# A change to a kernel

A Trainium2 kernel in raw Bass. Each change is traced through the code before it is run; then its result is given, and at the end why.

## The inputs

From the reference program:

~~~python
kernel_name = 'mk_gnn_preln_d4_gnn_r32_7f8534'
~~~

The reference program's inputs, by name, type and shape:

~~~text
x: float32 [3125, 256]
src: int32 [50000]
dst: int32 [50000]
edge_weight: float32 [50000]
L0_gnn_eps: float32 [1]
L0_gnn_W1: float32 [256, 256]
L0_gnn_b1: float32 [256]
L0_gnn_g1: float32 [256]
L0_gnn_be1: float32 [256]
L0_gnn_W2: float32 [256, 256]
L0_gnn_b2: float32 [256]
L0_gnn_g2: float32 [256]
L0_gnn_be2: float32 [256]
L1_gnn_W1: float32 [256, 256]
L1_gnn_b1: float32 [256]
L1_gnn_W2: float32 [512, 256]
L1_gnn_b2: float32 [256]
L1_gnn_Wl: float32 [512, 256]
L1_gnn_bl: float32 [256]
L1_gnn_root_idx: int32 [128]
L2_gnn_W: float32 [256, 256]
L2_gnn_b: float32 [256]
L3_gnn_W1: float32 [256, 1024]
L3_gnn_att_src1: float32 [4, 256]
L3_gnn_att_dst1: float32 [4, 256]
L3_gnn_b1: float32 [1024]
L3_gnn_gn_w: float32 [1024]
L3_gnn_gn_b: float32 [1024]
L3_gnn_gn_ms: float32 [1024]
L3_gnn_W2: float32 [1024, 256]
L3_gnn_att_src2: float32 [1, 256]
L3_gnn_att_dst2: float32 [1, 256]
L3_gnn_b2: float32 [256]
~~~

## The kernel

This version passes the check below. Parts that the changes do not touch are left out, as marked.

~~~python
from contextlib import ExitStack
import concourse.bass as bass
from concourse import mybir
ALU = mybir.AluOpType
ACT = mybir.ActivationFunctionType
F32 = mybir.dt.float32
BF16 = mybir.dt.bfloat16
I32 = mybir.dt.int32
U32 = mybir.dt.uint32
U16 = mybir.dt.uint16
AX_X = mybir.AxisListType.X
N = 3125
Q = 125
NB = N // Q
D = 256
KT = D // 128
E = 50000
EC = E // Q
HEADS = 4
WIDE = HEADS * D
CT = WIDE // 128
ROWS = NB * 128
SC = 8
NSC = EC // SC
EA = 4
ECC = EC // EA
ZQ = 4
ZR = 10
MG = 4
NMG = EC // MG
ROW = 3200
TRASH = ROWS * ROW
HALF = [(0, 13), (13, 12)]
COLS = [nj * Q for j0, nj in HALF]
CHUNKS = [[(0, 4 * Q), (4 * Q, 4 * Q), (8 * Q, 4 * Q), (12 * Q, Q)], [(0, 4 * Q), (4 * Q, 4 * Q), (8 * Q, 4 * Q)]]
MGROUPS = [[(0, 4), (4, 4), (8, 4), (12, 1)], [(0, 4), (4, 4), (8, 4)]]
PAIRS_OF = [[(b, min(2, nj - b)) for b in range(0, nj, 2)] for j0, nj in HALF]
SIZES = [4, 4, 4, 4, 4, 2, 2, 1]
PG = [(sum(SIZES[:g]), SIZES[g]) for g in range(len(SIZES))]
PARTS = 5
PB = NB // PARTS
PW = PB * Q
LCHUNKS = [(0, 3 * Q), (3 * Q, 2 * Q)]
PUNITS = [(g, part) for g in range(len(SIZES)) for part in range(PARTS)]
def slots_of(units):
    slot, width, count, prior = [], [], [], []
# ... lines 47 to 61 left out
SLOT, WIDTH, COUNT, PRIOR, USES = slots_of(PUNITS)
LAYERS = 6
TS = 3
CS = 3
STEPS = 2 * HEADS
LCR = 6
HCR = 6
TR = 4
YR = 6
LATER = 2
LN_EPS = 1e-5
BN_EPS = 1e-5
ROUND = 12582912.0
CREDIT = 2
class Chain:
    def __init__(self, eng, sem):
        self.eng, self.sem, self.n, self.iv, self.per = eng, sem, 0, None, 0
    def value(self):
        return self.n if self.iv is None else self.iv * self.per + self.n
    def mark(self, ins):
        self.n += 1
        ins.then_inc(self.sem, 1)
    def join(self, but=0):
        self.eng.wait_ge(self.sem, self.value() - but)
    def __call__(self, ins):
        self.mark(ins)
        self.join()
    def loop(self, trips, per):
        with self.eng.Fori(0, trips) as iv:
            n0 = self.n
            self.iv, self.per = iv, per
            yield iv
            assert self.n - n0 == per, (self.n - n0, per)
        self.iv = None
        self.n = n0 + per * trips
def gnn_stack(nc, x, src, dst, edge_weight, eps0, W01, b01, g01, be01, W02, b02, g02, be02,
              W11, b11, W12, b12, Wl1, bl1, root_idx, W2, b2, W31, as31, ad31, b31, gnw, gnb, gnms,
              W32, as32, ad32, b32, out):
    with ExitStack() as ctx:
        sems = {}
        def S(name):
            if name not in sems:
                sems[name] = ctx.enter_context(nc.semaphore(name))
            return sems[name]
        def sb(name, shape, dt=F32):
            return ctx.enter_context(nc.sbuf_tensor(name, shape, dt))
        pairs = nc.dram_tensor("pairs", (TRASH + 2 * SC * 128, 2), F32, kind="Internal").ap()
        wt_d = nc.dram_tensor("wt_d", (NB, 128, N), F32, kind="Internal").ap()
        ct_d = nc.dram_tensor("ct_d", (NB, 128, N), U16, kind="Internal").ap()
        uv_d = [nc.dram_tensor(f"uv{s}_d", (HEADS + 1, 2, COLS[s]), F32, kind="Internal").ap() for s in range(2)]
        WCH = [(h0 * Q + o, w) for h, (h0, nh) in enumerate(HALF) for o, w in CHUNKS[h]]
        wide_d = [nc.dram_tensor(f"wide{c}_d", (128, CT, w), F32, kind="Internal").ap() for c, (o, w) in enumerate(WCH)]
        den_d = [[nc.dram_tensor(f"den{a}{h}_d", (128, COLS[h] - 4 * Q), F32, kind="Internal").ap() for h in range(2)]
                 for a in range(2)]
        x_d = nc.dram_tensor("x_d", (Q, NB * D), F32, kind="Internal").ap()
        pair_rows = pairs[0:TRASH, :].rearrange("(i p c) t -> i p c t", p=128, c=ROW)
        X = sb("X", [128, NB, D])
        H = sb("H", [128, NB, D])
        B = sb("B", [128, NB * D])
        Fb = sb("Fb", [128, KT * N])
        R = sb("R", [128, 4 * N])
        PT = sb("PT", [128, 4 * 4 * Q])
        Bn = B[:, :].rearrange("p (j f) -> p j f", f=D)
        F = Fb[:, :].rearrange("p (k n) -> p k n", k=KT)
        G = R[:, 0:2 * N].rearrange("p (k n) -> p k n", k=KT)
        Xf, Hf = [t[:, :, :].rearrange("p j f -> p (j f)") for t in (X, H)]
        LW = COLS[0]
        HW = LW // 2 + 1
        def pair_rows_at(i):
            s, m = SLOT[i], 2 * WIDTH[i]
            return R[:, s * 4 * PW:(s + WIDTH[i]) * 4 * PW].rearrange("p (m n t) -> p m n t", m=m, t=2)
        WSTF = [R[:, 16 * PW:20 * PW], B[:, 2816:2816 + 4 * PW]]
        CSTF = [PT[:, 0:2 * PW], B[:, 0:2 * PW]]
        def stage_at(i):
            s, h = divmod(SLOT[i], 2)
            w = WSTF[s][:, h * 2 * PW:(h + WIDTH[i]) * 2 * PW]
            c = CSTF[s][:, h * PW:(h + WIDTH[i]) * PW].bitcast(U16)
            return w.rearrange("p (b c) -> p b c", b=PB), c.rearrange("p (b c) -> p b c", b=PB)
        aggL = R[:, 0:2 * LW].rearrange("p (k c) -> p k c", k=KT)
        C16 = [R[:, 2 * LW + s * HW:2 * LW + (s + 1) * HW].bitcast(U16) for s in range(CS)]
        TL = [R[:, 2 * N + s * LW:2 * N + (s + 1) * LW] for s in range(TS)]
# ... lines 143 to 146 left out
        LC = [R[:, TR * LW + s * HW:TR * LW + (s + 1) * HW].bitcast(U16) for s in range(LCR)]
        TT = [R[:, s * LW:(s + 1) * LW] for s in range(TR)]
        UV = [[t[:, 0:2 * LW], t[:, 2 * LW:2 * N]] for t in (Hf, B)]
        LCH = [B[:, s * HW:(s + 1) * HW].bitcast(U16) for s in range(HCR)]
# ... lines 151 to 159 left out
        NYC = len(CHUNKS[0]) + len(CHUNKS[1])
# ... lines 161 to 190 left out
        asc = sb("asc", [128, 3, HEADS * NB])
        asb = sb("asb", [128, 3, NB])
        mcol = sb("mcol", [128, 2, HALF[0][1]])
        uvc = sb("uvc", [128, 2 * HALF[0][1]])
        dcol = sb("dcol", [128, HALF[0][1]])
        degp = sb("degp", [128, PARTS, NB])
        rootp = sb("rootp", [128, KT, 7])
        idxn = sb("idxn", [128, 7])
        kb = sb("kb", [128, 4, HEADS + 1])
        idx_i = sb("idx_i", [128, 1], I32)
        trash = sb("trash", [128, 2, SC])
        trash_i = sb("trash_i", [128, 2 * SC], I32)
        span = sb("span", [128, 4])
        S0 = 2816 + 4 * PW
        spans = B[:, S0:S0 + 4 * ECC]
        touch = B[:, S0 + 4 * ECC:S0 + 8 * ECC].rearrange("p (k t) -> p k t", k=4)
        landed = PT[:, 800:800 + NMG]
        rwait = B[:, S0 + 8 * ECC:S0 + 10 * ECC].rearrange("p (k t) -> p k t", k=2).bitcast(I32)
        CW = EA * Q
        src_i = Fb[0:ECC, 0:CW].bitcast(I32)
        dst_i = Fb[0:ECC, CW:2 * CW].bitcast(I32)
        wgt_c = Fb[0:ECC, 2 * CW:3 * CW]
        key_c = Fb[0:ECC, 3 * CW:4 * CW]
        e1 = Fb[0:ECC, 4 * CW:5 * CW]
        e2 = Fb[0:ECC, 5 * CW:6 * CW]
        eblk = Fb[0:ECC, 6 * CW:7 * CW]
        key = Fb[0:Q, 7 * CW:7 * CW + EC]
        wgt = Fb[0:Q, 7 * CW + EC:7 * CW + 2 * EC]
        keyd = Fb[0:Q, 7 * CW + 2 * EC:7 * CW + 3 * EC]
        vals = Fb[0:Q, 7 * CW + 3 * EC:7 * CW + 5 * EC].bitcast(BF16).rearrange("p (c t) -> p c t", t=4)
        key_u = w31[:, 0, 0:EC].bitcast(U32)
        val = w31[:, 1, 0:2 * EC].rearrange("p (c t) -> p c t", t=2)
        bmax = sb("bmax", [128, 1])
        bmin = sb("bmin", [128, 1])
        bminf = PT[:, 900:900 + NMG]
        tnum = PT[:, 1000:1000 + NMG]
        rsel = PT[:, 0:len(PG) * NMG].rearrange("p (g t) -> p g t", g=len(PG))
        rneedf = sb("rneedf", [128, len(PG)])
        rneed = sb("rneed", [128, len(PG)], I32)
        later = sb("later", [128, 2, SC])
        keyf = sb("keyf", [128, 2, SC])
        e1f, e2f = [Fb[0:Q, k * CW:k * CW + EC] for k in (4, 5)]
        bneed = sb("bneed", [128, NMG], I32)
        M0 = 2 * N
        W = SC * Q
        TRI = R[0:Q, M0:M0 + CW]
        TW = [R[0:Q, M0 + CW + i * (W // 2):M0 + CW + (i + 1) * (W // 2)].bitcast(BF16) for i in range(SC)]
        att1 = [B[:, 0:WIDE], B[:, WIDE:2 * WIDE]]
        att2 = [B[:, 2 * WIDE:2 * WIDE + D], B[:, 2 * WIDE + D:2 * WIDE + 2 * D]]
        att_junk = B[:, 2 * WIDE + 2 * D:2 * WIDE + 3 * D]
        ps = ctx.enter_context(nc.psum_tensor("ps", [128, 8, 512], F32))
        block = ctx.enter_context(nc.Block())
        NCH = [(n0, min(4 * Q, N - n0)) for n0 in range(0, N, 4 * Q)]
        JP = [(j, min(2, NB - j)) for j in range(0, NB, 2)]
        CB = [(j, min(4, NB - j)) for j in range(0, NB, 4)]
        NE = HALF[0][1]
        CBE = [(j, min(4, NE - j)) for j in range(0, NE, 4)]
        CBL = [(j, min(4, NB - j)) for j in range(NE, NB, 4)]
        QG = [(k, j, nj) for j, nj in CBL for k in range(KT)]
        EARLY = [(j, half) for j in range(NE) for half in range(2)]
        LATE = [(j, half) for half in range(2) for j in range(NE, NB)]
        ES = 3
        HE = [len(EARLY[i::ES]) if i < ES else 0 for i in range(HCR)]
        EB = [t.bitcast(U16) for t in (Fb[:, 2 * LW:2 * LW + HW], wB[:, 0:HW], R[:, TR * LW + LCR * HW:TR * LW + (LCR + 1) * HW])]
        macc0 = [PT[:, 0:LW], wA[:, 0:COLS[1]]]
        FE = wA[:, COLS[1]:COLS[1] + KT * 4 * Q].rearrange("p (k n) -> p k n", k=KT)
        EARLY_S = {13: 0, 15: 1, 17: 2, 18: 3}
        EARLY_MAX = {}
        for j in range(14, NB):
            n0 = sum(len(v) for v in EARLY_MAX.values())
            EARLY_MAX[j] = range(n0, n0 + 1)
        BESIDE = sum(len(v) for v in EARLY_MAX.values())
        XAT = {LCR + 7 + 2 * i: (i * 5 * D, (i + 1) * 5 * D) for i in range(NB // 5)}
        GT = (STEPS - 2) // 2 * KT
        WS = 3
        WSLOT = [(c % WS) * CT * 4 * Q for c in range(len(WCH))]
        WBLK = [n0 // Q for n0, nn in WCH] + [NB]
        NL0, NTR = 4 * len(PUNITS), PB * len(PUNITS)
        def items(k):
            layer, h = divmod(k, 2)
            if layer:
                return [("out", b0, nb) for b0, nb in PAIRS_OF[h]]
            nc_ = len(CHUNKS[h])
            seq = []
            for c in range(nc_ + 1):
                if c < nc_:
                    seq += [("mid", c, co) for co in range(KT)]
                if c:
                    seq += [("bn", b0, nb) for b0, nb in PAIRS_OF[h] if 4 * (c - 1) <= b0 < 4 * c]
            return seq
        AUX = [("w2T", None)] + [("root1", None), ("rootr1", None)]
        PLAN = [[[] for j in range(NB)] for k in range(LAYERS + 1)]
        PLAN[0][NB - 1] = [1]
        PLAN[1][0] = [2]
        for k in range(LAYERS):
            at = 1 if k + 1 < 4 else 2
            for it in items(k):
                AUX.append((it, k))
                PLAN[k + 1][min(at, NB - 1)].append(len(AUX) - 1)
                at += 1
            if k == 1:
                AUX.append(("rootr2", None))
                PLAN[2][at].append(len(AUX) - 1)
            if k == 3:
                AUX.append(("norms", None))
                PLAN[4][10].append(len(AUX) - 1)
            if k == 4:
                for n, (g_, kk) in enumerate([(g_, kk) for g_ in range(3) for kk in range(KT)] + [(3, KT)]):
                    AUX.append((("turn", g_, kk), None))
                    PLAN[5][11 + n].append(len(AUX) - 1)
        NORMS = [it for it, kk in AUX].index("norms")
        TURNED = {it[1]: i for i, (it, kk) in enumerate(AUX) if it[0] == "turn"}
        NAUX = len(AUX)
        MID = {}
        for a_, (it, k) in enumerate(AUX):
            if it[0] == "mid":
                MID[(k, it[1], it[2])] = len(MID)
        FIRST = [min(i for i, (it, kk) in enumerate(AUX) if kk == k) for k in range(LAYERS)]
        LAST = [max(i for i, (it, kk) in enumerate(AUX) if kk == k) for k in range(LAYERS)]
        EVA = [sum(4 if i % 2 == 0 else 3 for i in range(k)) for k in range(LAYERS + 1)]
        EVD = [3 * k for k in range(LAYERS + 1)]
        vsq = asb[:, 0, 0:KT * HEADS].rearrange("p (k h) -> p k h", k=KT)
        vsb = asb[:, 1, 0:CT]
        HW_SEQ = []
        for g_ in range(len(CB) + 1):
            if g_ < len(CB):
                HW_SEQ += [("turn", g_, k) for k in range(KT)]
            if g_:
                j, nj = CB[g_ - 1]
                HW_SEQ += [("mul", g_ - 1, b) for b in range(j, j + nj, 2)]
        def hw_blocks(g, b):
            j, nj = CB[g]
            return min(2, j + nj - b)
        HT = PT[:, :].rearrange("p (s k n) -> p s k n", s=2, k=KT)
        bst1 = st[:, 0:KT * 2 * PARTS, :].rearrange("p (k m) s -> p k m s", k=KT)
        base, total = {}, 0
        for stage_name, groups in (("hw", len(HW_SEQ)), ("y2", KT * len(NCH)), ("l0", len(JP)),
                                   ("h5", len(QG)), ("z3", NB)):
            base[stage_name] = total
            total += groups
        def bank_of(f, c):
            return (f * 3 + c, 0) if c < 3 else (6, f * Q)
        def ev_acts(k):
            return 4 if k % 2 == 0 else 3
        def results(k):
            half = k % 2
            if k >= STEPS:
                return 1 + len(PAIRS_OF[half])
            return 1 + 3 * len(CHUNKS[half]) + (len(MGROUPS[half]) + 1 if k < STEPS - 2 else 0)
        PRE = [len(MGROUPS[0]) + 1, len(MGROUPS[1]) + 1]
# ... lines 341 to 343 left out
        YN = STEPS // 2 * KT * NYC
        def yn(k, c, co):
            return (k // 2) * KT * NYC + (k % 2) * KT * len(CHUNKS[0]) + c * KT + co
        DPE = STEPS - 2
        DQ = [(1, 0, 2 * Q), (1, 1, 0)]
        def first_of(p):
            return len(MGROUPS[p % 2]) + 1 if p < STEPS - 2 else 0
        def sum_count(q):
            k, j = divmod(q, NB)
            return (NB // 2 if j % 2 else NB - NB // 2) * k + j // 2
        denQ = PT[:, LW:LW + 3 * Q]
        def den_span(k):
            return (0, 0) if k < DPE else (0, COLS[k % 2])
        def den_adds(q):
            k, j = divmod(q, NB)
            return sum(NB for i in range(k) if den_span(i)[1]) + (j if k < STEPS + 2 and den_span(k)[1] else 0)
        EVS = [7, 6]
        ev0 = [sum(EVS[i % 2] for i in range(k)) for k in range(STEPS + 3)]
        LAND = 4
        PART = [(0, 112), (112, Q)]
        ZREG = 64
        ORDER = [MG - 1, 1, 2, 0]
        LNP = [(0, 0, NB), (1, 0, NB)] + [(l,) + HALF[h] for l in (2, 3) for h in range(2)]
        LNAT = 9
        WLOADS = 25
        def lnpart(l, half):
            return l if l < 2 else 2 * l - 2 + half
        NCHH = [(HALF[h][0] * Q + o, w) for h in range(2) for o, w in CHUNKS[h]]
        colb = sb("colb", [128, 2 * KT])
        @block.sync
        def _(sp):
# ... lines 375 to 450 left out
            def lc_load(r, j, half):
                sp.dma_start(LC[r % LCR][:, 0:COLS[half]], ct_d[j, :, HALF[half][0] * Q:HALF[half][0] * Q + COLS[half]])\
                    .then_inc(S(f"lc_in{r % LCR}"), 16)
            def uv_rows(n, row, half, set_):
                nj = HALF[half][1]
                sp.wait_ge(S("uvr_made"), n + 1)
                sp.dma_start(uv_d[half][row].rearrange("t (j q) -> (t j) q", q=Q), uvr[0:2 * nj, :])\
                    .then_inc(S("uv_out"), 16)
                sp.wait_ge(S("uv_out"), 16 * (n + 1))
                sp.dma_start(UV[set_][half], uv_d[half][row].rearrange("t c -> (t c)").partition_broadcast(128))\
                    .then_inc(S(f"uv_in{half}"), 16)
            def y_store(k, c, co):
                n = yn(k, c, co)
                c += k % 2 * len(CHUNKS[0])
                o, w = WCH[c]
                sp.wait_ge(S("y_made"), n + 1)
                sp.dma_start(wide_d[c][:, (k // 2) * KT + co, :], yT[:, n % YR, 0:w]).then_inc(S(f"y_out{n % YR}"), 16)
            def result_out(p, i):
                y0 = first_of(p) + 1 + len(CHUNKS[p % 2])
                if y0 <= i < y0 + 2 * len(CHUNKS[p % 2]):
                    y_store(p, (i - y0) // KT, (i - y0) % KT)
                if p < STEPS - 2 and i == first_of(p) - 1:
                    uv_rows(p + 2, p // 2 + 1, p % 2, 0)
# ... lines 474 to 477 left out
            for r in range(LCR, len(LATE)):
                sp.wait_ge(S("l3_max"), len(EARLY) + r - LCR + 1)
                lc_load(r, *LATE[r])
            uv_rows(0, 0, 0, 0)
# ... lines 482 to 502 left out
            def stores_done(n):
                for s in range(YR):
                    sp.wait_ge(S(f"y_out{s}"), 16 * len(range(s, n, YR)))
            def wide_load(c):
                n0, nn = WCH[c]
                sp.dma_start(R[:, WSLOT[c]:WSLOT[c] + CT * nn], wide_d[c].rearrange("p t n -> p (t n)"))\
                    .then_inc(S(f"wide_in{c % WS}"), 16)
# ... lines 510 to 542 left out
        def _(pool):
# ... lines 544 to 562 left out
            def first_two(k):
                pool.wait_ge(S(f"first_two{k % LAND}"), 32 * (k // LAND + 1))
            def last_two(k):
                pool.wait_ge(S(f"last_two{k % LAND}"), 32 * (k // LAND + 1))
# ... lines 567 to 605 left out
            pool.wait_ge(S("aux_pe"), LAST[3] + 1)
            for r, (j, half) in enumerate(EARLY):
                if r >= ES:
                    pool.wait_ge(S("l3_max"), r - ES + 1)
                pool.dma_start(EB[r % ES][:, 0:COLS[half]], ct_d[j, :, HALF[half][0] * Q:HALF[half][0] * Q + COLS[half]])\
                    .then_inc(S(f"hc_in{r % ES}"), 16)
            def hc_load(r):
                half = r % 2
                pool.dma_start(LCH[r % HCR][:, 0:COLS[half]],
                             ct_d[r // 2, :, HALF[half][0] * Q:HALF[half][0] * Q + COLS[half]])\
                    .then_inc(S(f"hc_in{r % HCR}"), 16)
# ... lines 617 to 629 left out
            def den_back(p, a):
                w = COLS[p % 2]
                pool.wait_ge(S(f"den_sum{a}"), 16 * sum_count((p + 1) * NB + a))
                if a == 0:
                    pool.wait_ge(S("aux_full"), aux0[p - 1] + first_of(p - 1) + 1 if p else sum(PRE))
                    pool.dma_start(PT[:, 4 * Q:w], den_d[0][p % 2]).then_inc(S("den_back"), 16)
                    return
                pool.wait_ge(S("den_back"), 32 * p + 16)
                pool.dma_start(PT[:, 4 * Q:w], den_d[1][p % 2], accum_op=ALU.add).then_inc(S("den_back"), 16)
# ... lines 639 to 654 left out
        def _(pe):
            mm = nc.tensor.matmul
            def ring_wait(name, n):
                if n >= 4 or (n == 0 and base[name]):
                    pe.wait_ge(S("ring_ev"), base[name] + max(n - 3, 0))
            def features_group(n, node_major, k, j, nj):
                for m in range(nj):
                    last = tr(ps[:, n % 4, m * Q:(m + 1) * Q], node_major[0:Q, j + m, k * 128:(k + 1) * 128],
                              ident[0:Q, 0:Q])
                last.then_inc(S("ring_pe"), 1)
            def feature_product(name, w, inp, ready=None):
                n = 0
                for m, (n0, nn) in enumerate(NCH):
                    if ready:
                        pe.wait_ge(S(ready), KT * (m + 1))
                    for c in range(KT):
                        ring_wait(name, n)
                        for k in range(KT):
                            last = mm(ps[:, n % 4, 0:nn], w[:, k, c * 128:(c + 1) * 128], inp[:, k, n0:n0 + nn],
                                      start=k == 0, stop=k == KT - 1)
                        last.then_inc(S("ring_pe"), 1)
                        n += 1
            def to_nodes(name, feat, ready):
                for n, (j, nj) in enumerate(JP):
                    pe.wait_ge(S(ready), KT * ((j + nj - 1) // 4 + 1))
                    ring_wait(name, n)
                    for m in range(nj):
                        for k in range(KT):
                            last = tr(ps[0:Q, n % 4, m * D + k * 128:m * D + (k + 1) * 128],
                                      feat[:, k, (j + m) * Q:(j + m + 1) * Q], ident[:, :])
                    last.then_inc(S("ring_pe"), 1)
# ... lines 686 to 703 left out
            def key_rows(t):
                if t >= 2:
                    pe.wait_ge(S("same_made"), SC * (t - 1))
                for c in range(SC):
                    k = key[:, t * SC + c:t * SC + c + 1]
                    last = tr(ps[0:Q, (t % 2) * 2 + c // 4, c % 4 * Q:(c % 4 + 1) * Q], k.to_broadcast([Q, Q]),
                              ident[0:Q, 0:Q])
                last.then_inc(S("rows_made"), 1)
            def sums(t):
                if t >= 2:
                    pe.wait_ge(S("merged"), t - 1)
                for c0 in range(SC):
                    pe.wait_ge(S("same_made"), SC * t + c0 + 1)
                    for c in range(c0, c0 // MG * MG + MG):
                        last = mm(ps[0:Q, 4 + t % 2, c * 4:(c + 1) * 4], TW[c0][:, c * Q:(c + 1) * Q],
                                  vals[:, t * SC + c0, :], start=c0 == 0 and c == 0, stop=c0 == c, skip_group_check=True)
                    last.then_inc(S("same_used"), 1)
# ... lines 721 to 911 left out
            def score_columns(j0, nj):
                for j in range(j0, j0 + nj):
                    for k in range(KT):
                        last = mm(ps[0:Q, 6, j * 2 * HEADS:(j + 1) * 2 * HEADS], F[:, k, j * Q:(j + 1) * Q],
                                  va[:, k, :], start=k == 0, stop=k == KT - 1)
                return last
# ... lines 918 to 931 left out
            def aux_bank(a, two, first):
                n = a - 1 if two and not first else a
                if n > 0:
                    pe.wait_ge(S("aux_free"), n)
                return 6 + a % 2 if two else 7
            def max_columns(half, g, bank, acc=macc):
                b0, nb = MGROUPS[half][g]
                for b in range(nb):
                    last = tr(ps[0:Q, bank, b * Q:(b + 1) * Q],
                                               acc[half][0:Q, (b0 + b) * Q:(b0 + b + 1) * Q], ident[0:Q, 0:Q])
                last.then_inc(S("aux_full"), 1)
            def uv_columns(n, half, bank):
                nj = HALF[half][1]
                pe.wait_ge(S("uv_made"), n + 1)
                tr(ps[0:2 * nj, bank, 0:Q], uvc[0:Q, 0:2 * nj], ident[0:Q, 0:Q])\
                    .then_inc(S("aux_full"), 1)
            def prelude_first(a0, sem, n, n0, acc):
                for g in range(len(MGROUPS[0])):
                    bank = aux_bank(a0 + g, True, g == 0)
                    if g == 0:
                        pe.wait_ge(S(sem), n)
                    max_columns(0, g, bank, acc)
                uv_columns(n0, 0, aux_bank(a0 + PRE[0] - 1, True, False))
            def prelude_second(a0, sem, n, n0, acc, i):
                if not 0 <= i < PRE[1]:
                    return
                bank = aux_bank(a0 + PRE[0] + i, False, False)
                if i == 0:
                    pe.wait_ge(S(sem), n)
                if i < PRE[1] - 1:
                    max_columns(1, i, bank, acc)
                else:
                    uv_columns(n0 + 1, 1, bank)
            def den_columns(p, bank):
                j0, nj = HALF[p % 2]
# ... lines 967 to 980 left out
            def den_row(p, c, bank):
                o, w = CHUNKS[p % 2][c]
                if c == 0:
                    pe.wait_ge(S("den_inverted"), p + 1)
                for b in range(o // Q, (o + w) // Q):
                    last = tr(ps[:, bank, b * Q - o:(b + 1) * Q - o], dcol[0:Q, b:b + 1].to_broadcast([Q, 128]),
                              ident[0:Q, 0:Q])
                last.then_inc(S("aux_full"), 1)
            def project(p, c, co, bank):
                o, w = CHUNKS[p % 2][c]
                if c == 0 and co == 0:
                    pe.wait_ge(S("agg_ev"), ev0[p + 1])
                m = (p // 2) * D + co * 128
                for f in range(KT):
                    last = mm(ps[:, bank, 0:w], w31[:, f, m:m + 128], aggT[0][:, f, o:o + w], start=f == 0, stop=f == KT - 1)
                last.then_inc(S("aux_full"), 1)
# ... lines 997 to 1014 left out
            def unit(q, rows):
# ... lines 1016 to 1037 left out
                last.then_inc(S("l3_pe"), 1)
            prelude_first(0, "l3_max", len(EARLY) + len(LATE) // 2, 0, macc0)
            for q in range(STEPS * NB):
                unit(q, Bn)
# ... lines 1042 to 1049 left out
            def wide_block(n, slot, b, t0, t1):
                for t in range(t0, t1):
                    last = mm(ps[0:Q, n % 4, 0:D + 2], slot[:, t, b * Q:(b + 1) * Q], w32[:, t, :], start=t == 0, stop=False)
                if t1 == CT:
                    mm(ps[0:Q, n % 4, 0:D], ones[0:1, 0:Q], bcs[0:1, 4, :], start=False, stop=True).then_inc(S("ring_pe"), 1)
            n = 0
            for c, (n0, nn) in enumerate(WCH):
                slot = R[:, WSLOT[c]:WSLOT[c] + CT * nn].rearrange("p (t n) -> p t n", t=CT)
                if c == 0:
# ... lines 1059 to 1069 left out
            def out_pair(p, n, bank):
                b0, nb = PAIRS_OF[p % 2][n]
                if n == 0:
                    pe.wait_ge(S("agg_ev"), ev0[p + 1])
                for m in range(nb):
                    for f in range(KT):
                        last = tr(ps[0:Q, bank, m * D + f * 128:m * D + (f + 1) * 128],
                                                   aggT[1][:, f, (b0 + m) * Q:(b0 + m + 1) * Q], ident[:, :])
                last.then_inc(S("aux_full"), 1)
            def out_result(p, i, two=False):
                if not 0 <= i < results(p):
                    return
                bank = aux_bank(aux0[p] + i, two, i == 0)
                if i == 0:
                    den_columns(p, bank)
                else:
                    out_pair(p, i - 1, bank)
# ... lines 1087 to 1096 left out
        def _(act):
# ... lines 1098 to 1101 left out
            def normalise(l, half, dst):
                p = lnpart(l, half)
                act.wait_ge(S("ln_var"), p + 1)
                j0, nj = LNP[p][1:]
                a(lns[0:Q, 4, j0:j0 + nj], lns[0:Q, 3, j0:j0 + nj], ACT.Sqrt).then_inc(S("ln_std"), 1)
                act.wait_ge(S("ln_aff"), p + 1)
                for j in range(j0, j0 + nj):
                    a(dst[0:Q, j, :], X[0:Q, j, :], ACT.Relu,
                      scale=lns[0:Q, 4, j:j + 1], bias=lns[0:Q, 5, j:j + 1]).then_inc(S("ln_done"), 1)
# ... lines 1111 to 1123 left out
            def plane_store(i):
                g, part = PUNITS[i]
                j0, nb = PG[g]
                wst, cst = stage_at(i)
                act.wait_ge(S("tr_ev"), PB * (i + 1))
                bb = part * PB
                act.dma_start(wt_d[bb:bb + PB, :, j0 * Q:(j0 + nb) * Q].rearrange("b p c -> p b c"),
                              wst[:, :, 0:nb * Q]).then_inc(S(f"planes_st{SLOT[i]}"), 16)
                with nc.allow_non_contiguous_dma(reason="columns of a block"):
                    act.dma_start(ct_d[bb:bb + PB, :, j0 * Q:(j0 + nb) * Q].rearrange("b p c -> p b c"),
                                  cst[:, :, 0:nb * Q]).then_inc(S(f"planes_st{SLOT[i]}"), 16)
# ... lines 1135 to 1148 left out
            def normalise_features(bn, src_, buf):
                act.wait_ge(S(bn + "_var"), 1)
                a(aff[:, 1, 0:KT], aff[:, 0, 0:KT], ACT.Sqrt).then_inc(S(bn + "_std"), 1)
                act.wait_ge(S(bn + "_aff"), 1)
                for n0, nn in NCH:
                    for c in range(KT):
                        a(buf[:, c, n0:n0 + nn], src_[:, c, n0:n0 + nn], ACT.Relu, scale=aff[:, 2, c:c + 1],
                          bias=aff[:, 3, c:c + 1]).then_inc(S(bn + "_done"), 1)
            def batch_norm(y, bn, buf, bias):
                n = 0
                for n0, nn in NCH:
                    for c in range(KT):
                        act.wait_ge(S("ring_pe"), base[y] + n + 1)
                        a(buf[:, c, n0:n0 + nn], ps[:, n % 4, 0:nn], ACT.Identity, bias=cols[:, bias, c:c + 1])\
                            .then_inc(S("ring_ev"), 1)
                        n += 1
                normalise_features(bn, buf, buf)
# ... lines 1166 to 1213 left out
            def exp_unit(q):
                k, j = divmod(q, NB)
                w = COLS[k % 2]
                act.wait_ge(S("l3_a"), q + 1)
                t = TT[q % TR][0:Q, 0:w]
                s2 = asc[0:Q, 2, (k // 2) * NB + j:(k // 2) * NB + j + 1] if k < STEPS else asb[0:Q, 2, j:j + 1]
                a(t, t, ACT.Exp, bias=s2).then_inc(S("l3_exp"), 1)
# ... lines 1221 to 1244 left out
            act.wait_ge(S("gn_aff"), 1)
            def wide_normalise(c, n0, nn):
                act.wait_ge(S(f"wide_in{c % WS}"), 16 * (c // WS + 1))
                slot = R[:, WSLOT[c]:WSLOT[c] + CT * nn].rearrange("p (t n) -> p t n", t=CT)
                for t in range(CT):
                    if c == 0 and t == GT:
                        act.wait_ge(S("gn_var"), 2)
                        a(aff[:, 1, GT:CT], aff[:, 0, GT:CT], ACT.Sqrt).then_inc(S("gn_std"), 1)
                        act.wait_ge(S("gn_aff"), 2)
                    a(slot[:, t, :], slot[:, t, :], ACT.Relu, scale=aff[:, 2, t:t + 1], bias=aff[:, 3, t:t + 1])\
                        .then_inc(S("wide_norm"), 1)
            def wide_evac(n):
                act.wait_ge(S("ring_pe"), base["z3"] + n + 1)
                a(H[0:Q, n, :], ps[0:Q, n % 4, 0:D], ACT.Copy)
                a(asb[0:Q, 0, n:n + 1], ps[0:Q, n % 4, D:D + 1], ACT.Identity, scale=kb[0:Q, 0, HEADS:HEADS + 1],
                  bias=small[0:Q, 1:2])
                a(ald[0:Q, n, 0:2], ps[0:Q, n % 4, D:D + 2], ACT.Copy).then_inc(S("ring_ev"), 1)
            for c, (n0, nn) in enumerate(WCH):
                wide_normalise(c, n0, nn)
                if c:
                    for n in range(WBLK[c - 1], WBLK[c]):
# ... lines 1266 to 1274 left out
        def _(dve):
# ... lines 1276 to 1286 left out
            def block_of(out_, in_i, tmp):
                link(cp(out_, in_i))
                link(ts(tmp, out_, 1.0 / Q, 0.5 / Q - 0.5, ALU.mult, ALU.add))
                link(ts(tmp, tmp, ROUND, None, ALU.add))
                link(ts(tmp, tmp, ROUND, None, ALU.subtract))
            dve.wait_ge(S("dst_in"), 16)
            block_of(e1, dst_i, e2)
            link.mark(v_.tensor_reduce(out=bmin[0:ECC, 0:1], in_=e2, axis=AX_X, op=ALU.min))
            v_.tensor_reduce(out=bmax[0:ECC, 0:1], in_=e2, axis=AX_X, op=ALU.max).then_inc(S("need_raw"), 1)
            link.mark(v_.tensor_reduce(out=span[0:ECC, 0:1], in_=e1, axis=AX_X, op=ALU.max))
            link.mark(v_.tensor_reduce(out=span[0:ECC, 1:2], in_=e1[:, 0:3 * Q], axis=AX_X, op=ALU.max))
            link.mark(v_.tensor_reduce(out=span[0:ECC, 2:3], in_=e1[:, 0:Q], axis=AX_X, op=ALU.min))
            link(v_.tensor_reduce(out=span[0:ECC, 3:4], in_=e1[:, Q:CW], axis=AX_X, op=ALU.min))
# ... lines 1300 to 1327 left out
            def same(t, c):
                k = key[:, t * SC + c:t * SC + c + 1]
                if c == 0:
                    dve.wait_ge(S("rows_made"), t + 1)
                if t:
                    dve.wait_ge(S("same_used"), SC * (t - 1) + c + 1)
                lo, b = c % MG * Q, c // MG
                stt(TW[c][:, b * CW + lo:(b + 1) * CW], ps[0:Q, (t % 2) * 2 + b, lo:CW], k, TRI[:, 0:CW - lo],
                    ALU.is_equal, ALU.mult, accum_out=later[0:Q, t % 2, c:c + 1]).then_inc(S("same_made"), 1)
            def merged(t):
                dve.wait_ge(S("same_used"), SC * (t + 1))
                dve.wait_ge(S("same_made"), SC * (t + 1))
                link.join()
                cc = slice(t * SC, (t + 1) * SC)
                sums = ps[0:Q, 4 + t % 2, 0:4 * SC].rearrange("p (c t) -> p c t", t=4)
                n_ = later[0:Q, t % 2, :]
                link.mark(v_.tensor_reduce(out=val[0:Q, cc, 0], in_=sums[:, :, 0:3], axis=AX_X, op=ALU.add))
                link.mark(cp(val[0:Q, cc, 1], sums[:, :, 3]))
                link.join()
                link(stt(keyf[0:Q, t % 2, :], n_, 1.0, keyd[:, cc], ALU.is_equal, ALU.mult))
                tt(key_u[0:Q, cc], keyf[0:Q, t % 2, :], trash[0:Q, t % 2, :], ALU.add).then_inc(S("merged"), 1)
            def stats_of(j):
                v_.bn_stats(st[0:Q, j, :], X[0:Q, j, :]).then_inc(S("ln_st"), 1)
            def ln_scale(l, half, fold=False):
                p = lnpart(l, half)
                j0, nj = LNP[p][1:]
                L = [lns[0:Q, k, j0:j0 + nj] for k in range(6)]
# ... lines 1355 to 1369 left out
            for t in range(NSC):
# ... lines 1371 to 1374 left out
                if t == 1:
# ... lines 1376 to 1381 left out
                    link(tt(far[:, 2:NMG], hi[:, 0:n2], low[:, 2:NMG], ALU.is_ge))
                    link(tt(near[:, 1:NMG], near[:, 1:NMG], ends[:, 1:NMG], ALU.max))
                    link(tt(near[:, 2:NMG], near[:, 2:NMG], far[:, 2:NMG], ALU.max))
                    stt(rwait[0:1, 0, 0:n1], near[:, 1:NMG], 32.0, landed[0:1, 0:n1], ALU.mult, ALU.add)\
                        .then_inc(S("rwait_made"), 1)
                    stt(rwait[0:1, 1, 0:n2], near[:, 2:NMG], 32.0, landed[0:1, 0:n2], ALU.mult, ALU.add)\
                        .then_inc(S("rwait_made"), 1)
                if t == 2:
# ... lines 1390 to 1392 left out
                    link.join()
                    link(v_.tensor_reduce(out=rneedf[0:1, :], in_=rsel[0:1, :, :], axis=AX_X, op=ALU.max))
                    ts(rneed[0:1, :], rneedf[0:1, :], 1.0, None, ALU.max).then_inc(S("rneed_made"), 1)
                if t == 3:
                    dve.wait_ge(S("x_in"), 32)
# ... lines 1398 to 1401 left out
                if t == 5 + NB:
# ... lines 1403 to 1405 left out
                    ts(pick[:, :], node[:, :], small[:, 4:5], None, ALU.is_equal).then_inc(S("pick_made"), 1)
                    for c, (n0, nn) in enumerate(NCHH):
                        link.mark(ts(idxn[:, c:c + 1], small[:, 4:5], float(n0), None, ALU.subtract))
                    link.join()
                    ts(epsI[0:Q, :], ident[0:Q, 0:Q], small[0:Q, 5:6], None, ALU.mult).then_inc(S("eps_made"), 1)
            merged(NSC - 1)
            dve.wait_ge(S("merged"), NSC)
            def sum_stats(part, c, k):
                o, w = LCHUNKS[c]
                link.mark(v_.bn_stats(bst1[:, k, 2 * part + c, :], F[:, k, part * PW + o:part * PW + o + w]))
# ... lines 1416 to 1446 left out
            def bn_affine(bn, g_, be, centre, op):
                dve.wait_ge(S(bn + "_std"), 1)
                link(v_.reciprocal(aff[:, 1, 0:KT], aff[:, 1, 0:KT]))
                link(tt(aff[:, 2, 0:KT], aff[:, 1, 0:KT], cols[:, g_, :], ALU.mult))
                link(tt(aff[:, 4, 0:KT], aff[:, 2, 0:KT], centre, ALU.mult))
                tt(aff[:, 3, 0:KT], cols[:, be, :], aff[:, 4, 0:KT], op).then_inc(S(bn + "_aff"), 1)
            def bn_stats(y, bn, buf, g_, be):
                n = 0
                for m, (n0, nn) in enumerate(NCH):
                    for c in range(KT):
                        dve.wait_ge(S("ring_ev"), base[y] + n + 1)
                        link.mark(v_.bn_stats(bst[:, c, m, :], buf[:, c, n0:n0 + nn]))
                        n += 1
                link.join()
# ... lines 1461 to 1477 left out
            link(v_.tensor_reduce(out=norm[0:Q, :], in_=degp[0:Q, :, :].rearrange("p a j -> p j a"), axis=AX_X, op=ALU.add))
            ts(norm[0:Q, :], norm[0:Q, :], 1.0, 1.0, ALU.subtract, ALU.max).then_inc(S("deg_max"), 1)
            dve.wait_ge(S("bn1_done"), KT * len(NCH))
            bn_stats("y2", "bn2", F, 4, 5)
# ... lines 1482 to 1494 left out
            def root_row(src_, leaky):
                if leaky:
                    link(ts(small[:, 26:28], src_, 0.01, None, ALU.mult))
                    link(tt(rootc[:, :], small[:, 26:28], src_, ALU.max))
                else:
                    link(cp(rootc[:, :], src_))
                for k in range(KT):
                    link.mark(ts(rootb[:, k, :], ones[:, 0:Q], rootc[:, k:k + 1], None, ALU.mult))
                link.join()
                dve.sem_inc(S("rootb"), 1)
            def aux_in(a):
# ... lines 1506 to 1525 left out
                elif it[0] == "mid":
# ... lines 1527 to 1535 left out
                    link(stt(pjunk[:, 0:w], iota[:, 0:w], idxn[:, g:g + 1], f, ALU.is_equal, ALU.mult,
                             accum_out=rootp[:, co, g:g + 1]))
                    stt(f, f, 0.01, f, ALU.mult, ALU.max).then_inc(S("f2_done"), 1)
                elif it[0] == "bn":
                    b0, nb = it[1], it[2]
# ... lines 1541 to 1545 left out
                elif k // 2 == 1:
# ... lines 1547 to 1552 left out
                    dve.wait_ge(S("aux_dve"), a + 1)
                    link(stt(t, t, 0.01, t, ALU.mult, ALU.max))
                    xx = X[0:Q, j0:j0 + nb, :]
                    link(tt(xx, xx, tj, ALU.add))
# ... lines 1557 to 1569 left out
            def evac_f1(k):
# ... lines 1571 to 1581 left out
                for c, (o, w) in enumerate(CHUNKS[k % 2][0:3]):
                    t = aggL[:, 1, o:o + w]
                    dve.wait_ge(S("evD"), EVD[k] + c + 1)
                    stt(t, t, 0.01, t, ALU.mult, ALU.max).then_inc(S("f3D"), 1)
                for c, (o, w) in enumerate(CHUNKS[k % 2]):
                    t = aggL[:, 0, o:o + w] if c < 3 else aggL[:, :, o:o + w]
                    dve.wait_ge(S("evA"), EVA[k] + c + 1)
                    stt(t, t, 0.01, t, ALU.mult, ALU.max).then_inc(S("f3A"), 1)
            def count_tile(q):
                n = q - 4 * NB
# ... lines 1592 to 1619 left out
            def weight_norms():
                for k in range(KT):
                    link.mark(tt(vsq[:, k, :], va[:, k, 0:HEADS], va[:, k, 0:HEADS], ALU.mult))
                ab = asb[:, 2, 0:3 * CT].rearrange("p (s t) -> p s t", s=3)
                link.mark(stt(ab[:, 0, :], colw[:, 1, :], -1.0, colw[:, 1, :], ALU.mult, ALU.max))
                link.mark(stt(ab[:, 1, :], colw[:, 2, :], -1.0, colw[:, 2, :], ALU.mult, ALU.max))
                link(stt(ab[:, 2, :], w32[:, :, D], -1.0, w32[:, :, D], ALU.mult, ALU.max))
                link(stt(ab[:, 0, :], ab[:, 0, :], 1.001 * N ** 0.5, ab[:, 1, :], ALU.mult, ALU.add))
                link(tt(vsb, ab[:, 0, :], ab[:, 2, :], ALU.mult))
                dve.sem_inc(S("vsq_made"), 1)
            def norm_factors():
                dve.wait_ge(S("norms_sqrt"), 1)
                link(ts(kb[:, 1, 0:HEADS], kb[:, 1, 0:HEADS], 16.02, 1e-20, ALU.mult, ALU.add))
                link(ts(kb[:, 1, HEADS:HEADS + 1], kb[:, 0, HEADS:HEADS + 1], 1.001, 1e-20, ALU.mult, ALU.add))
                link(ts(kb[:, 2, :], kb[:, 1, :], 4.0, None, ALU.mult))
                link.mark(ts(kb[:, 3, :], kb[:, 1, :], -2.0 + 4e-6, None, ALU.mult))
                link(v_.reciprocal(kb[:, 0, :], kb[:, 2, :]))
            def score_scales(j0, nj, n):
                dve.wait_ge(S("ald_mm"), n)
                cols8 = ps[0:Q, 6, j0 * 2 * HEADS:(j0 + nj) * 2 * HEADS].rearrange("p (j w h) -> p w h j", w=2, h=HEADS)
                for h in range(HEADS):
                    link.mark(ts(asc[0:Q, 0, h * NB + j0:h * NB + j0 + nj], cols8[:, 0, h, :], kb[0:Q, 0, h:h + 1], 0.5,
                                 ALU.mult, ALU.add))
                for row, by in ((1, 0.8), (2, 0.2)):
                    link.mark(ts(asc[0:Q, row, :].rearrange("p (h j) -> p h j", h=HEADS)[:, :, j0:j0 + nj], cols8[:, 0], by,
                                 None, ALU.mult))
                link(cp(ald[0:Q, j0:j0 + nj, :].rearrange("p j h -> p h j"), cols8[:, 1]))
            def max_unit(t, dst, score, first, done, name):
                if first:
                    ts(dst, t, score, None, ALU.min).then_inc(S(name), 1)
                else:
                    dve.wait_ge(S(name), done)
                    stt(dst, t, score, dst, ALU.min, ALU.max).then_inc(S(name), 1)
            def early_max(r):
                j, half = EARLY[r]
                dve.wait_ge(S(f"hc_in{r % ES}"), 16 * (r // ES + 1))
                max_unit(EB[r % ES][0:Q, 0:COLS[half]], macc0[half][0:Q, :], asc[0:Q, 0, j:j + 1], j == 0, r - 1, "l3_max")
            for q in range(LAYERS * NB):
                k, j = divmod(q, NB)
                if q == 4:
                    attention_columns()
                    weight_norms()
                if q == 5 * NB + 7:
                    norm_factors()
                if k and j == (2 if k >= 4 else 0):
                    evac_f1(k - 1)
                if q + 1 >= 4 * NB and q + 1 < LAYERS * NB:
                    count_tile(q + 1)
                for a in PLAN[k][j]:
                    aux_in(a)
                    if AUX[a][0] == "norms" or AUX[a][0][0] == "turn":
                        continue
                    if a == LAST[1]:
                        link(v_.tensor_reduce(out=small[:, 28:30], in_=rootp[:, :, :], axis=AX_X, op=ALU.add))
                        dve.wait_ge(S("aux_pe"), 3)
                        root_row(small[:, 28:30], False)
                    if a == LAST[2]:
                        ln_scale(2, 0, True)
                    if a == LAST[3]:
                        ln_scale(2, 1, True)
                    if a == LAST[4]:
                        ln_scale(3, 0)
                if k == 5 and j in EARLY_S:
                    score_scales(*CBE[EARLY_S[j]], EARLY_S[j] + 1)
                    dve.sem_inc(S("asc_made"), 1)
                if k == 5 and j in EARLY_MAX:
                    for r in EARLY_MAX[j]:
                        early_max(r)
            evac_f1(LAYERS - 1)
            left = BESIDE
            for j in range(NB):
                for a in PLAN[LAYERS][j]:
                    aux_in(a)
                    if left < len(EARLY):
                        early_max(left)
                        left += 1
            ln_scale(3, 1)
            for r in range(left, len(EARLY) - 5):
                early_max(r)
            for n, (k, j, nj) in enumerate(QG):
                dve.wait_ge(S("ring_pe"), base["h5"] + n + 1)
                cp(F[:, k, j * Q:(j + nj) * Q], ps[:, n % 4, 0:nj * Q]).then_inc(S("ring_ev"), 1)
            for r in range(len(EARLY) - 5, len(EARLY)):
                early_max(r)
            score_scales(NE, NB - NE, len(CBE) + 1)
            dve.sem_inc(S("asc_made"), 1)
            def max_out(a, half, g, adc, hd, bank):
                b0, nb = MGROUPS[half][g]
                nj = HALF[half][1]
                dve.wait_ge(S("aux_full"), a + 1)
                v_.tensor_reduce(out=mcol[0:Q, 0, b0:b0 + nb], in_=ps[0:Q, bank, 0:nb * Q].rearrange("p (b q) -> p b q", q=Q),
                                 axis=AX_X, op=ALU.max).then_inc(S("aux_free"), 1)
                if b0 + nb < nj:
                    return
                dve.wait_ge(S("aux_free"), a + 1)
                m0, m1 = mcol[0:Q, 0, 0:nj], mcol[0:Q, 1, 0:nj]
                link(ts(m0, m0, kb[0:Q, 2, hd:hd + 1], kb[0:Q, 3, hd:hd + 1], ALU.mult, ALU.add))
                link(tt(m0, m0, adc, ALU.add))
                link(stt(m1, m0, 0.2, m0, ALU.mult, ALU.max))
                link.mark(tt(uvc[0:Q, 0:nj], adc, m1, ALU.subtract))
                link(stt(uvc[0:Q, nj:2 * nj], adc, 0.2, m1, ALU.mult, ALU.subtract))
                dve.sem_inc(S("uv_made"), 1)
            def uv_out(a, n, half, bank):
                nj = HALF[half][1]
                dve.wait_ge(S("aux_full"), a + 1)
                if n:
                    dve.wait_ge(S("uv_out"), 16 * n)
                cp(uvr[0:2 * nj, :], ps[0:2 * nj, bank, 0:Q]).then_inc(S("aux_free"), 1)
                dve.wait_ge(S("aux_free"), a + 1)
                dve.sem_inc(S("uvr_made"), 1)
            def ad_of(h, half):
                j0, nj = HALF[half]
                return ald[0:Q, j0:j0 + nj, h]
            def prelude_first_in(a, n, adc, hd):
                for g in range(len(MGROUPS[0])):
                    max_out(a + g, 0, g, adc, hd, 6 + (a + g) % 2)
                g = len(MGROUPS[0])
                uv_out(a + g, n, 0, 6 + (a + g) % 2)
            def prelude_second_in(a, n, adc, hd, i):
                if 0 <= i < PRE[1] - 1:
                    max_out(a + PRE[0] + i, 1, i, adc, hd, 7)
                elif i == PRE[1] - 1:
                    uv_out(a + PRE[0] + i, n, 1, 7)
            def den_inverse(a, p, bank):
                nj = HALF[p % 2][1]
                d0, d1 = den_span(p)
                dve.wait_ge(S("aux_full"), a + 1)
                if p < DPE:
                    nb = DQ[p % 2][0]
                    d0, d1 = 4 * Q, COLS[p % 2]
                    if d1:
                        link.mark(v_.reciprocal(dcol[0:Q, d0 // Q:d1 // Q], ps[0:Q, bank, d0 // Q:d1 // Q]))
                    link(v_.reciprocal(dcol[0:Q, 0:4 * nb].rearrange("p (c i) -> p i c", i=nb),
                                       ps[0:Q, bank, 128:128 * (nb + 1)].rearrange("p (i c r) -> p i c r", i=nb, c=4)[:, :, :, 0]))
                    dve.sem_inc(S("aux_free"), 1)
                else:
                    v_.reciprocal(dcol[0:Q, 0:nj], ps[0:Q, bank, 0:nj]).then_inc(S("aux_free"), 1)
                dve.wait_ge(S("aux_free"), a + 1)
                dve.sem_inc(S("den_inverted"), 1)
            def den_row_out(a, o, w, bank):
                dve.wait_ge(S("aux_full"), a + 1)
                cp(rden[:, o:o + w], ps[:, bank, 0:w]).then_inc(S("aux_free"), 1)
            def y_out(a, k, c, co, bank):
                n = yn(k, c, co)
                o, w = CHUNKS[k % 2][c]
                dve.wait_ge(S("aux_full"), a + 1)
                dve.wait_ge(S("aux_free"), a)
                if n >= YR:
                    dve.wait_ge(S(f"y_out{n % YR}"), 16 * (n // YR))
                    dve.wait_ge(S("gst_made"), n - YR + 1)
                tt(yT[:, n % YR, 0:w], ps[:, bank, 0:w], rden[:, o:o + w], ALU.mult).then_inc(S("aux_free"), 1)
                dve.wait_ge(S("aux_free"), a + 1)
                dve.sem_inc(S("y_made"), 1)
# ... lines 1773 to 1809 left out
            def score(q):
# ... lines 1811 to 1822 left out
                if j == 0:
                    dve.wait_ge(S(f"uv_in{half}"), 16 * (k // 2 + 1))
                stt(TT[q % TR][0:Q, 0:w], u[0:Q, 0:w], s8, u[0:Q, w:2 * w], ALU.add, ALU.max).then_inc(S("l3_a"), 1)
            def weights(q):
                k, j = divmod(q, NB)
                half, w = k % 2, COLS[k % 2]
                r = len(LATE) + q
                t, lc = TT[q % TR][0:Q, 0:w], LC[r % LCR][0:Q, 0:w]
                dve.wait_ge(S(f"lc_in{r % LCR}"), 16 * (r // LCR + 1))
                if k < STEPS - 2:
                    max_unit(lc, macc[half][0:Q, :], asc[0:Q, 0, (k // 2 + 1) * NB + j:(k // 2 + 1) * NB + j + 1],
                             j == 0, 2 * NB + q, "l3_max")
                dve.wait_ge(S("l3_exp"), q + 1)
                stt(t, t, 1.0, lc, ALU.min, ALU.mult).then_inc(S("l3_t"), 1)
            def attention(q0, q1, beside):
                score(q0)
                score(q0 + 1)
                for q in range(q0, q1):
                    if q + 2 < q1:
                        score(q + 2)
                    if q > q0:
                        den_add(q - 1)
                    weights(q)
                    beside(q)
                den_add(q1 - 1)
            for r, (j, half) in enumerate(LATE):
                dve.wait_ge(S(f"lc_in{r % LCR}"), 16 * (r // LCR + 1))
                max_unit(LC[r % LCR][0:Q, 0:COLS[half]], macc0[half][0:Q, :], asc[0:Q, 0, j:j + 1], False, len(EARLY) + r,
                         "l3_max")
                if r == len(LATE) // 2 + 3:
                    prelude_first_in(0, 0, ad_of(0, 0), 0)
            def results_in(q):
                k, j = divmod(q, NB)
                if k:
                    result_in(k - 1, j - 2 - LATER)
                else:
                    prelude_second_in(0, 1, ad_of(0, 1), 0, j - 1 - LATER)
# ... lines 1860 to 1913 left out
            def outs_in(q):
                k, j = divmod(q, NB)
                if k == STEPS:
                    prelude_second_in(pre2, STEPS + 1, ad_of(1, 1), HEADS, j - 1 - LATER)
                if k == STEPS + 1:
                    if j == 0:
                        dve.wait_ge(S("x_back"), 32 * len(XAT))
                    out_in(STEPS, j - 2 - LATER)
# ... lines 1922 to 1924 left out
_INS = ["x", "src", "dst", "edge_weight", "L0_gnn_eps", "L0_gnn_W1", "L0_gnn_b1", "L0_gnn_g1", "L0_gnn_be1",
# ... lines 1926 to 1929 left out
def kernel(**inputs):
# ... lines 1931 to 1936 left out
    for name in _INS:
        a = _np.ascontiguousarray(inputs[name])
        arrays["in_" + name] = a
        args.append(nc.dram_tensor("in_" + name, a.shape, _mybir.dt.from_np(a.dtype), kind="ExternalInput").ap())
    args.append(nc.dram_tensor("out_0", (N, D), F32, kind="ExternalOutput").ap())
# ... lines 1942 to 1945 left out
~~~

## The check

Each version is built for the chip and then run in the instruction-level simulator with its race detector on. The run must end, and the outputs must be finite and agree with the reference within bounds. A version can fail by a data race, a semaphore race, a deadlock, NaN or inf, wrong values, a read of memory that it has not written, or a refusal by the build. The simulator fills memory that was never written with NaN and refuses most reads of bytes that still belong to an earlier tile.

## Change 1, to the kernel above

~~~diff
--- before.py
+++ after.py
@@ -258,7 +258,7 @@
         EARLY_MAX = {}
         for j in range(14, NB):
             n0 = sum(len(v) for v in EARLY_MAX.values())
-            EARLY_MAX[j] = range(n0, n0 + 1)
+            EARLY_MAX[j] = range(n0, n0 + 1 + (j + 1) % 2)
         BESIDE = sum(len(v) for v in EARLY_MAX.values())
         XAT = {LCR + 7 + 2 * i: (i * 5 * D, (i + 1) * 5 * D) for i in range(NB // 5)}
         GT = (STEPS - 2) // 2 * KT
~~~

### Trace

1. The single hunk: `EARLY_MAX[j]` gets length `1 + (j + 1) % 2` instead of 1. It touches `BESIDE`, the position of the `early_max(r)` calls in the VectorE stream, semaphores `hc_in0..2`, `l3_max`, `asc_made`, and buffers `EB[0..2]`, `macc0`, `asc[:, 0, :]`. No shape, bank or allocation changes.

2. New ranges. Even j has length 2, odd j has length 1. j=14: r 0,1. j=15: 2. j=16: 3,4. j=17: 5. j=18: 6,7. j=19: 8. j=20: 9,10. j=21: 11. j=22: 12,13. j=23: 14. j=24: 15,16. `BESIDE` = 6×2 + 5 = 17, before 11. `len(EARLY)` = 13×2 = 26.

3. Is every r still run once, in order? After the loop, `left = BESIDE` = 17 advances once per item of `PLAN[6]`, which is `items(5)`: layer 2, h=1, `PAIRS_OF[1]` has 6 pairs. So r 17..22 run and `left` = 23. Before the change: r 11..16, `left` = 17.
Then `range(left, len(EARLY) - 5)` is `range(23, 21)`, empty. Then `range(len(EARLY) - 5, len(EARLY))` runs r 21..25. So r=21 and r=22 run twice: 23 + 5 = 28 calls instead of 26. The suspicion is confirmed.

4. Are the scores ready for the earlier calls? `early_max(r)` reads `asc[0:Q, 0, j:j + 1]` with block r//2. `CBE` = (0,4), (4,4), (8,4), (12,1), scaled at j = 13, 15, 17, 18. At j=14 block 0; r=8 (block 4) at j=19; r=16 (block 8) at j=24. Each writer precedes its reader, and `score_scales` ends in `link(cp(...))`, whose join covers all marks. Closed.

5. The repeated calls on VectorE. Each `max_unit` does `then_inc(S(name), 1)`. After the first r=22, `l3_max` reaches 23. The second r=21 waits `hc_in0 >= 16 * (21 // 3 + 1)` = 128, long met, and `l3_max >= r - 1` = 20, met. It reads `EB[0]` and raises the count to 24. The second r=22 waits `hc_in1 >= 128`, reads `EB[1]`, count 25. Final count after the early phase: 28.

6. Who writes `EB[0]` and `EB[1]` meanwhile? The pool loop: `pool.wait_ge(S("l3_max"), r - ES + 1)` then `dma_start(EB[r % ES]...)`. For r=24 the wait is 22, met by the first r=21; the DMA writes `EB[0][:, 0:1625]`. For r=25 the wait is 23, met by the first r=22; it writes `EB[1][:, 0:1500]`. These waits are met by unique increments in the first pass, so the semaphore use here is still clean.
The second r=21 reads `EB[0][0:Q, 0:1500]` after waiting only for 128 on `hc_in0`; the r=24 DMA brings 144. Does anything between order it? Between lie the remaining `aux_in`, the first r=22, `ln_scale(3, 1)` and the `QG` copies waiting on `ring_pe`. The printed lines show no wait on `hc_in0 >= 144` until r=24 itself. The pool issues the DMA without waiting on it in the printed loop. The Trainium skill, "DMA: Bandwidth & Descriptors", states that only the full completion increment tells that data landed. So the DMA write and the VectorE read of `EB[0]` are unordered; likewise r=25's write and the second r=22's read of `EB[1]`. This holds on every schedule.

7. Could a wait of 128 passing while the semaphore moves to 144 count as a semaphore race? VectorE had already passed that wait value in the first r=21, before the r=24 DMA could issue, so the increments meeting it are fixed. Not a semaphore fault.

8. Later users of the shifted count. `sp.wait_ge(S("l3_max"), len(EARLY) + r - LCR + 1)`: for r=6 the value is 27, now met by early r=24 rather than LATE r=0, so `lc_load` can overwrite `LC[0]` unread: another race. `prelude_first(0, "l3_max", 38, ...)` releases TensorE two units early onto `macc0`. The `done` waits `len(EARLY) + r` and `2 * NB + q` fall two short, leaving read-after-write on the accumulators unguarded. All of these need a count of 27 or more, reached after the second r=21.

9. Values. The second r=21 would fold block 12's half-0 counts into `macc0[1]` with block 10's score: wrong maxima at the end. Extra increments only loosen waits, so no deadlock. `aux_in` and `ln_scale` are partly left out and are not relied on.

10. Ranking. The first fault met is the second `early_max(21)` reading `EB[0]` against the r=24 pool DMA, unordered on any schedule. The `LC` and `macc0` races and wrong values follow. The forecast is a data race.

Verdict before the run: it fails with a data race (chance of passing: 3 in 100).

### Result

The version failed with a data race.

~~~text
RaceCondition: Single-core race (core 0)
READ(Fb) without proper synchronization with prior op WRITE(Fb) that updates hc_in0 to 144, but this READ only waited on hc_in0 >= 128. The prior op is SDMA packets on SWDGE queue 0 (qPoolDynamic) engines 0,1,2,3,4,5,6,7,8,9,10,11,12,13,14,15 (#424 on engine 0).
Prior Instruction I-6334 :  PL DMACopy wait:S[l3_max]>=22 out=[dt.uint16@Fb_set+6500:[[12500, 128], [1, 1625]]] in=[dt.uint16@ct_d_set+4800000:[[3125, 128], [1, 1625]]] queue=qPoolDynamic mode=Copy oob_is_err=True cce_op=AluOpType.bypass single_packet=False ant_dge_precooked=False  update:S[hc_in0]+=16
Current Instruction I-22041 : DVE TensorScalarPtr wait:S[l3_max]>=20 out=[dt.float32@wA_set:[[2560, 125], [1, 1500]]] in=[dt.uint16@Fb_set+6500:[[12500, 125], [1, 1500]], dt.float32@asc_set+10:[[300, 125], [1, 1]], dt.float32@wA_set:[[2560, 125], [1, 1500]]] op0=AluOpType.min reverse0=False op1=AluOpType.max reverse1=False apply_transpose=False is_tensor_scalar_addr=False is_scalar_tensor_tensor=True is_tensor_tensor_scan=False negate_second_output=False  update:S[l3_max]++1
~~~

## Trying a fix

Steps 3 and 6 found it: I-22041 is the second `early_max(21)`, whose wait of 128 on `hc_in0` leaves it racing I-6334, the r=24 load bringing 144. The beside-`aux_in` calls must stop at 21, where the unchanged tail of five begins; every r then runs once.

~~~diff
--- before.py
+++ after.py
@@ -1691,5 +1691,5 @@
                 for a in PLAN[LAYERS][j]:
                     aux_in(a)
-                    if left < len(EARLY):
+                    if left < len(EARLY) - 5:
                         early_max(left)
                         left += 1
~~~

Calls 0 to 16 keep the change's new places, 17 to 20 run beside `aux_in`, the middle range is empty, and 21 to 25 follow the `QG` copies as in the passing version. `l3_max` ends this phase at 26 again, so the `LC` loads, `prelude_first` and the later `done` waits fit. No buffer or wait is added. The remaining risk is a left-out line that depends on the earlier placement of the calls; the failing run had already passed those calls. Chance of passing: 93 in 100.

The patched version passed the check.

The passing run confirms that the double run was the only fault the check met; the patched version was not run on a chip. The patch cures it by ending the calls beside `aux_in` at 20. It gives up part of the earlier placement: r = 21 and 22 return behind the `QG` copies, and the last two of the six items run without a call beside them. The 17 calls of `BESIDE` stay.

## Why change 1 failed

The deciding rule comes from the code: each r must be consumed exactly once, because `l3_max` counts hand the `EB` slots back. Before the change `left` ended at 17, and `range(left, len(EARLY) - 5)` filled 17..20 without overlap.

A chip would be exposed too (not run): the wait for 128 stays met while the r = 24 load overwrites `EB[0]`, and the Trainium skill, "DMA: Bandwidth & Descriptors", says that only the full completion count shows that data landed.

The trace in hindsight. Steps 3 and 6 hold and decide the case.

Step 8 is false in "All of these need a count of 27 or more": the `done` wait `len(EARLY) + r` for LATE r = 0 is 26. That is still reached after the second r = 21, so the ranking holds.

Step 6 could not see all of `aux_in` and `ln_scale`; the message settles that no wait there orders the pair. Step 9 is therefore false in "are not relied on": step 6's conclusion rests on those left-out lines holding no such wait. Step 8's later races and step 9's wrong maxima were not reached in the failing run; the patched version removes the surplus count and the repeated calls behind them.

To carry over. When a change moves more items of a counted sequence into an earlier loop, list the indices that every later loop runs, especially one with a fixed start such as `len(EARLY) - 5`. A repeated index can re-read a ring slot already handed back, and it shifts every later wait on the counting semaphore.
